# A change to a kernel

A Trainium2 kernel in Tile for eight cores. Each change is traced through the code before it is run; then its result is given, and at the end why.

## The reference

~~~python
import numpy as np
import jax
import jax.numpy as jnp
def _softmax(x, axis=-1):
    return jax.nn.softmax(x, axis=axis)
def _gelu(x):
    return jax.nn.gelu(x, approximate=True)
def _silu(x):
    return jax.nn.silu(x)
def _sigmoid(x):
    return jax.nn.sigmoid(x)
def _layernorm(x, axis=-1, eps=1e-05):
    m = jnp.mean(x, axis=axis, keepdims=True)
    v = jnp.var(x, axis=axis, keepdims=True)
    return (x - m) / jnp.sqrt(v + eps)
def _scatter_add(tgt, idx, src, axis=0):
    return tgt.at[idx].add(src)
def _segment_sum(src, seg, n):
    return jax.ops.segment_sum(src, seg, n)
kernel_name = 'mk_cond_seq_d1_seqx_r2_440f1b'
def setup_float32(seed: int=0):
    np.random.seed(seed)
    _w = jnp.asarray
    def _rec_inputs():
        import jax
        import jax.numpy as jnp
        _rk = jax.random.key(0)
        x = 1.648e-05 + 1 * jax.random.normal(jax.random.fold_in(_rk, 1), (8, 512, 576), jnp.float32)
        _lenS = 512 - jax.random.randint(jax.random.fold_in(_rk, 7), (8,), 0, max(1, 512 // 4) + 1, jnp.int32)
        _lenS2 = 512 - jax.random.randint(jax.random.fold_in(_rk, 8), (8,), 0, max(1, 512 // 4) + 1, jnp.int32)
        cond_1152 = 0.00914911 + 1.00357 * jax.random.normal(jax.random.fold_in(_rk, 11), (8, 576), jnp.float32)
        return (x, cond_1152)
    x, cond_1152 = _rec_inputs()
    def _L0_cond_setup():
        import math
        import jax, jax.numpy as jnp
        import numpy as np
        B, T, D = (8, 512, 576)
        H = 16
        E = 4
        EPS = 1e-06
        def _layer_norm(x):
            mu = jnp.mean(x, axis=-1, keepdims=True)
            var = jnp.mean(jnp.square(x - mu), axis=-1, keepdims=True)
            return (x - mu) * jax.lax.rsqrt(var + EPS)
        def _modulate(x, shift, scale):
            return x * (1.0 + scale) + shift
        def _attention(y, qkv_w, qkv_b, out_w, out_b):
            b, t, d = y.shape
            hd = d // H
            qkv = y @ qkv_w + qkv_b
            q, k, v = jnp.split(qkv, 3, axis=-1)
            q = q.reshape(b, t, H, hd).transpose(0, 2, 1, 3)
            k = k.reshape(b, t, H, hd).transpose(0, 2, 1, 3)
            v = v.reshape(b, t, H, hd).transpose(0, 2, 1, 3)
            scores = jnp.einsum('bhqd,bhkd->bhqk', q, k) / math.sqrt(hd)
            attn = jax.nn.softmax(scores, axis=-1)
            out = jnp.einsum('bhqk,bhkd->bhqd', attn, v)
            out = out.transpose(0, 2, 1, 3).reshape(b, t, d)
            return out @ out_w + out_b
        key = jax.random.key(0)
        ks = jax.random.split(key, 12)
        std = 0.02
        return {'x': jax.random.normal(ks[0], (B, T, D), dtype=jnp.float32), 'c': jax.random.normal(ks[1], (B, D), dtype=jnp.float32), 'qkv_w': jax.random.normal(ks[2], (D, 3 * D), dtype=jnp.float32) * std, 'qkv_b': jnp.zeros((3 * D,), dtype=jnp.float32), 'out_w': jax.random.normal(ks[3], (D, D), dtype=jnp.float32) * std, 'out_b': jnp.zeros((D,), dtype=jnp.float32), 'w1': jax.random.normal(ks[4], (D, E * D), dtype=jnp.float32) * std, 'b1': jnp.zeros((E * D,), dtype=jnp.float32), 'w2': jax.random.normal(ks[5], (E * D, D), dtype=jnp.float32) * std, 'b2': jnp.zeros((D,), dtype=jnp.float32), 'ada_w': jax.random.normal(ks[6], (D, 6 * D), dtype=jnp.float32) * std, 'ada_b': jnp.zeros((6 * D,), dtype=jnp.float32)}
    _L0_cond_all = _L0_cond_setup()
    _L0_cond_in = {k: v for k, v in _L0_cond_all.items() if k in ('qkv_w', 'qkv_b', 'out_w', 'out_b', 'w1', 'b1', 'w2', 'b2', 'ada_w', 'ada_b')}
    del _L0_cond_all
    return {'x': x, 'cond_1152': cond_1152, 'L0_cond_qkv_w': _L0_cond_in['qkv_w'], 'L0_cond_qkv_b': _L0_cond_in['qkv_b'], 'L0_cond_out_w': _L0_cond_in['out_w'], 'L0_cond_out_b': _L0_cond_in['out_b'], 'L0_cond_w1': _L0_cond_in['w1'], 'L0_cond_b1': _L0_cond_in['b1'], 'L0_cond_w2': _L0_cond_in['w2'], 'L0_cond_b2': _L0_cond_in['b2'], 'L0_cond_ada_w': _L0_cond_in['ada_w'], 'L0_cond_ada_b': _L0_cond_in['ada_b']}
def reference_float32(x, cond_1152, L0_cond_qkv_w, L0_cond_qkv_b, L0_cond_out_w, L0_cond_out_b, L0_cond_w1, L0_cond_b1, L0_cond_w2, L0_cond_b2, L0_cond_ada_w, L0_cond_ada_b):
    import jax
    import jax.numpy as jnp
    def _L0_cond_ref(x, c, qkv_w, qkv_b, out_w, out_b, w1, b1, w2, b2, ada_w, ada_b):
        import math
        import jax, jax.numpy as jnp
        import numpy as np
        B, T, D = (8, 512, 576)
        H = 16
        E = 4
        EPS = 1e-06
        def _layer_norm(x):
            mu = jnp.mean(x, axis=-1, keepdims=True)
            var = jnp.mean(jnp.square(x - mu), axis=-1, keepdims=True)
            return (x - mu) * jax.lax.rsqrt(var + EPS)
        def _modulate(x, shift, scale):
            return x * (1.0 + scale) + shift
        def _attention(y, qkv_w, qkv_b, out_w, out_b):
            b, t, d = y.shape
            hd = d // H
            qkv = y @ qkv_w + qkv_b
            q, k, v = jnp.split(qkv, 3, axis=-1)
            q = q.reshape(b, t, H, hd).transpose(0, 2, 1, 3)
            k = k.reshape(b, t, H, hd).transpose(0, 2, 1, 3)
            v = v.reshape(b, t, H, hd).transpose(0, 2, 1, 3)
            scores = jnp.einsum('bhqd,bhkd->bhqk', q, k) / math.sqrt(hd)
            attn = jax.nn.softmax(scores, axis=-1)
            out = jnp.einsum('bhqk,bhkd->bhqd', attn, v)
            out = out.transpose(0, 2, 1, 3).reshape(b, t, d)
            return out @ out_w + out_b
        mods = (jax.nn.silu(c) @ ada_w + ada_b)[:, None, :]
        m0, m1, m2, m3, m4, m5 = jnp.split(mods, 6, axis=-1)
        y = _modulate(_layer_norm(x), m0, m1)
        x = x + m2 * _attention(y, qkv_w, qkv_b, out_w, out_b)
        y = _modulate(_layer_norm(x), m3, m4)
        y = jax.nn.gelu(y @ w1 + b1, approximate=True)
        x = x + m5 * (y @ w2 + b2)
        return x
    x = _L0_cond_ref(x, cond_1152, L0_cond_qkv_w, L0_cond_qkv_b, L0_cond_out_w, L0_cond_out_b, L0_cond_w1, L0_cond_b1, L0_cond_w2, L0_cond_b2, L0_cond_ada_w, L0_cond_ada_b)
    return x
_drawn_inputs = setup_float32
def setup_float32(seed=0):
    import zlib
    import numpy as np
    out = dict(_drawn_inputs(seed))
    spreads = {'L0_cond_qkv_b': (0.0, 0.574),
     'L0_cond_out_b': (0.0, 0.1),
     'L0_cond_b1': (0.0, 0.452),
     'L0_cond_b2': (0.0, 0.286),
     'L0_cond_ada_b': (0.0, 0.1)}
    factors = {}
    for name, (base, spread) in spreads.items():
        noise = np.random.default_rng([zlib.crc32(name.encode()), seed]).standard_normal(out[name].shape)
        drawn = base * np.exp(spread * noise) if base else spread * noise
        out[name] = jnp.asarray(drawn.astype(out[name].dtype))
    for name, factor in factors.items():
        out[name] = (out[name] * factor).astype(out[name].dtype)
    return out
def setup_inputs():
    return {k: jnp.asarray(v).astype(jnp.bfloat16) for k, v in setup_float32(0).items()}
def reference(**inputs):
    out = reference_float32(**{k: v.astype(jnp.float32) for k, v in inputs.items()})
    return jax.tree.map(lambda v: v.astype(jnp.bfloat16), out)
~~~

## The kernel

This version passes the check below.

~~~python
import contextlib
from concourse import bass, mybir
from concourse.masks import make_identity
from concourse.libnrt import PhysicalAddress
from concourse.replica_groups import get_dma_mask_from_physical, logical_to_physical_core_id
BF = mybir.dt.bfloat16
F32 = mybir.dt.float32
I32 = mybir.dt.int32
AX = mybir.AxisListType.X
ACT = mybir.ActivationFunctionType
ALU = mybir.AluOpType
B, T, D, H, HD, E = 8, 512, 576, 16, 36, 4
F = E * D
EPS = 1e-6
KC = [(112 * i, 112) for i in range(4)] + [(448, 128)]
NT = T // 128
NM = F // 128
LIMIT = 70.0 * 6.0
def input_shard_spec():
    ax = ("core_a", "core_b", "hbm")
    return {"x": (ax, None, None), "cond_1152": (ax, None)}
def kernel(tc, ins, outs):
    nc = tc.nc
    x, c = ins["x"], ins["cond_1152"]
    qkv_w, qkv_b = ins["L0_cond_qkv_w"], ins["L0_cond_qkv_b"]
    out_w, out_b = ins["L0_cond_out_w"], ins["L0_cond_out_b"]
    w1, b1 = ins["L0_cond_w1"], ins["L0_cond_b1"]
    w2, b2 = ins["L0_cond_w2"], ins["L0_cond_b2"]
    ada_w, ada_b = ins["L0_cond_ada_w"], ins["L0_cond_ada_b"]
    out = outs[0]
    def row_ap(src, offset, dims):
        a = src[:].copy()
        return bass.AP(tensor=a.tensor, offset=a.offset + offset, ap=[list(d) for d in dims])
    with (
        tc.sbuf_pool(name="w", bufs=1) as wp,
        tc.sbuf_pool(name="act", bufs=1) as ap_,
        tc.sbuf_pool(name="p", bufs=5) as pp,
        tc.sbuf_pool(name="tmp", bufs=2) as tp,
        contextlib.ExitStack() as banks,
    ):
        def psum(ns, np_):
            banks.close()
            return (
                banks.enter_context(tc.psum_pool(name="ps_s", bufs=ns)),
                banks.enter_context(tc.psum_pool(name="ps_p", bufs=np_)),
            )
        pss, psp = psum(2, 4)
        identf = wp.tile([128, 128], F32, name="identf")
        make_identity(nc, identf[:])
        nc.scalar.preload_act_table_set("natural_log_exp_and_others")
        vec1 = wp.tile([32, 128], BF, name="vec1")
        vec2 = wp.tile([64, 128], BF, name="vec2")
        nc.vector.memset(vec1[:], 0.0)
        nc.vector.memset(vec2[:], 0.0)
        xt = wp.tile([128, NT, D], BF, name="xt")
        ada01 = wp.tile([128, 5, 2 * D], BF, name="ada01", tag="ada01")
        ada25 = wp.tile([128, 5, 4 * D], BF, name="ada25", tag="big")
        wqkv = wp.tile([128, 5, 3 * D], BF, name="wqkv", tag="wqkv")
        wo = wp.tile([128, 5, D], BF, name="wo")
        w1s = wp.tile([128, 5, F], BF, name="w1s")
        w2s = wp.tile([128, NM, D], BF, name="w2s")
        b2r = wp.tile([128, D], BF, name="b2r")
        b25 = wp.tile([128, 2, D], BF, name="b25")
        def load_kc(dst, src, c0, c1, eng, d0=None):
            e0 = c0 if d0 is None else d0
            e1 = e0 + c1 - c0
            eng.dma_start(out=dst[:112, 0:4, e0:e1], in_=src[0:448, c0:c1].rearrange("(k p) c -> p k c", p=112))
            eng.dma_start(out=dst[:, 4, e0:e1], in_=src[448:576, c0:c1])
        xv = x[0].rearrange("(p t) d -> p t d", t=NT)
        nc.sync.dma_start(out=xt[:, 0:2, :], in_=xv[:, 0:2, :])
        nc.scalar.dma_start(out=vec1[10:15, :], in_=row_ap(c, 0, [(112, 5), (1, 128)]))
        nc.sync.dma_start(out=vec1[0:10, :], in_=row_ap(ada_b, 0, [(D, 2), (112, 5), (1, 128)]))
        load_kc(ada01, ada_w, 0, 2 * D, nc.sync)
        nc.sync.dma_start(out=xt[:, 2:4, :], in_=xv[:, 2:4, :])
        for n in range(2):
            nc.gpsimd.dma_start(
                out=vec2[33 + 4 * n : 37 + 4 * n, :].rearrange("j (g d) -> j g d", g=4),
                in_=row_ap(qkv_b, n * D, [(144, 4), (36, 4), (1, 32)]),
            )
        qb = wp.tile([33, 2 * D], BF, name="qb")
        nc.gpsimd.dma_start(out=qb[32:33, :], in_=row_ap(qkv_b, 0, [(2 * D, 1), (1, 2 * D)]))
        nc.gpsimd.dma_start(out=vec2[0:18, :], in_=row_ap(b1, 0, [(128, NM), (1, 128)]))
        nc.gpsimd.dma_start(out=vec2[18:23, :], in_=row_ap(qkv_b, 2 * D, [(112, 5), (1, 128)]))
        nc.gpsimd.dma_start(out=vec2[44:64, :], in_=row_ap(ada_b, 2 * D, [(D, 4), (112, 5), (1, 128)]))
        for c0, c1 in ((0, 288), (D, D + 288), (288, D), (D + 288, 2 * D), (2 * D, 3 * D)):
            load_kc(wqkv, qkv_w, c0, c1, nc.sync)
        load_kc(ada25, ada_w, 2 * D, 6 * D, nc.sync, 0)
        nc.sync.dma_start(out=b25[:], in_=row_ap(ada_b, 2 * D, [(0, 128), (3 * D, 2), (1, D)]))
        load_kc(wo, out_w, 0, D, nc.sync)
        nc.sync.dma_start(out=wo[112:113, 0, :], in_=row_ap(out_b, 0, [(D, 1), (1, D)]))
        nc.sync.dma_start(out=b2r[:], in_=row_ap(b2, 0, [(0, 128), (1, D)]))
        nc.sync.dma_start(out=w2s[:], in_=w2[:, :].rearrange("(k p) c -> p k c", p=128))
        load_kc(w1s, w1, 0, F, nc.sync)
        ident = wp.tile([128, 128], BF, name="ident")
        gm = wp.tile([128, 4], F32, name="gm")
        jm = wp.tile([128, 4], F32, name="jm")
        sm = wp.tile([128, 4], F32, name="sm")
        qm = wp.tile([128, 1], F32, name="qm")
        perm = wp.tile([128, 128], BF, name="perm")
        ones = wp.tile([128, 1], F32, name="ones")
        nhalf = wp.tile([128, 1], F32, name="nhalf")
        epsb = wp.tile([128, 1], F32, name="epsb")
        vT1 = wp.tile([128, 32], F32, name="vT1")
        vT2 = wp.tile([128, 64], F32, name="vT2")
        yT = ap_.tile([128, 5, T], BF, name="yT", tag="yT")
        qT = ap_.tile([128, 5, T], BF, name="qT", tag="qT")
        kT = ap_.tile([128, 8, T], BF, name="kT", tag="kT")
        V = ap_.tile([128, NT, H, HD + 1], BF, name="V", tag="V")
        qam = wp.tile([128, 5], F32, name="qam")
        kam = wp.tile([128, 5], F32, name="kam")
        wx = wp.tile([128, 5, 128], BF, name="wx")
        xb = ap_.tile([128, NT, D], F32, name="xb")
        scb = wp.tile([128, 5, 128], BF, name="scb")
        b2m = wp.tile([128, D], F32, name="b2m")
        attn = ap_.tile([128, NT, H, HD], BF, name="attn")
        atn = attn[:].rearrange("p t h d -> p t (h d)")
        x2 = ap_.tile([128, NT, D], F32, name="x2")
        aT = ap_.tile([128, 5, T], BF, name="aT")
        y2T = ap_.tile([128, 5, T], BF, name="y2T", tag="yT")
        ET = mybir.EngineType
        order = lambda: tc.manual_schedule(engines={ET.PE, ET.Activation, ET.DVE, ET.Pool})
        def mods_mm(name, pair, ka, kb, ps=None):
            if ps is None:
                ps = psp.tile([128, 10], F32, name=name + "_ps", tag="p")
            for kk in range(ka, kb):
                kn = KC[kk][1]
                for n, m in enumerate(pair):
                    for ci, (c0, _) in enumerate(KC):
                        src = ada01 if m < 2 else ada25
                        col = (m if m < 2 else m - 2) * D + c0
                        nc.tensor.matmul(
                            ps[:, n * 5 + ci : n * 5 + ci + 1],
                            src[:kn, kk, col : col + 128],
                            sc[:kn, kk : kk + 1],
                            start=kk == 0 and n == 0 and ci == 0,
                            stop=kk == 4,
                            skip_group_check=True,
                        )
            return ps
        def mods_add(name, ps, bias):
            r = wp.tile([128, 10], F32, name=name)
            nc.vector.tensor_add(r[:], ps[:], bias)
            nc.vector.tensor_scalar_add(r[:, 5:10], r[:, 5:10], 1.0)
            return r
        def mods_row(r, n, hf):
            ps = psp.tile([128, 288], F32, name="mrow_ps", tag="p")
            sl = slice(hf * 288, hf * 288 + 288)
            for kk, (k0, kn) in enumerate(KC):
                c0 = 3 * n * D + hf * 288
                nc.tensor.matmul(ps[:], scb[:kn, kk, :], ada25[:kn, kk, c0 : c0 + 288], start=kk == 0, stop=kk == 4)
            nc.vector.tensor_add(r[:, sl], ps[:], b25[:, n, sl])
        def ln_stats(src, name):
            st = tp.tile([128, 2, 6], F32, name=name + "_st")
            for hf in range(2):
                nc.vector.bn_stats(st[:, hf, :], src[:, hf * 288 : hf * 288 + 288])
            mv = tp.tile([128, 2], F32, name=name + "_mv")
            nc.vector.bn_aggr(mv[:], st[:])
            return mv
        def ln_norm(src, t, mv, rs, name):
            xn = ap_.tile([128, D], BF, name=f"{name}_xn{t}", tag=f"xn{t}")
            nc.vector.tensor_scalar(xn[:], src, mv[:, 0:1], rs[:], ALU.subtract, ALU.mult)
            return xn
        def affine(eng, dst, src, mul, add):
            if eng == 0:
                nc.vector.tensor_scalar(dst, src, mul, add, ALU.mult, ALU.add)
            else:
                nc.scalar.activation(dst, src, ACT.Identity, bias=add, scale=mul)
        with order():
            nc.gpsimd.memset(ones[:], 1.0)
            nc.gpsimd.memset(nhalf[:], -0.5)
            nc.gpsimd.memset(epsb[:], EPS)
            for n in range(2):
                nc.gpsimd.tensor_copy(
                    vec2[32:33, :].rearrange("p (g n j d) -> p n g j d", g=4, n=2, j=4)[:, n],
                    qb[32:33, n * D : n * D + D].rearrange("p (j g d) -> p g j d", j=4, g=4)[:, :, :, 32:36],
                )
            nc.vector.tensor_copy(ident[:], identf[:])
            nc.vector.reduce_sum(gm[:], identf[:].rearrange("p (g r) -> p g r", g=4), axis=AX)
            for j in range(4):
                nc.vector.reduce_sum(jm[:, j : j + 1], identf[:].rearrange("p (g r) -> p g r", g=4)[:, :, 4 * j : 4 * j + 4], axis=mybir.AxisListType.XY)
            nc.vector.reduce_sum(sm[:], identf[:].rearrange("p (g r) -> p r g", g=4)[:, 16:20, :], axis=AX)
            nc.vector.reduce_sum(qm[:], jm[:], axis=AX)
            mvs, rss, xns = [], [], []
            ypair = [[None, None], [None, None]]
            def ln1_a(t):
                mv = ln_stats(xt[:, t, :], f"ln1{t}")
                lv = tp.tile([128, 1], F32, name=f"lv{t}")
                nc.scalar.activation(lv[:], mv[:, 1:2], ACT.Ln, bias=epsb[:])
                rs = tp.tile([128, 1], F32, name=f"rs{t}")
                nc.scalar.activation(rs[:], lv[:], ACT.Exp, scale=-0.5)
                mvs.append(mv)
                rss.append(rs)
            def ln1_b(t):
                xn = ln_norm(xt[:, t, :], t, mvs[t], rss[t], "ln1")
                if t % 2 == 0:
                    ypair[t // 2] = [psp.tile([128, 4, 256], BF, name=f"yps{t}{j}", tag="p") for j in range(2)]
                for kk, (k0, kn) in enumerate(KC):
                    nc.tensor.transpose(ypair[t // 2][kk % 2][:kn, kk // 2, t % 2 * 128 : t % 2 * 128 + 128], xn[:, k0 : k0 + kn], ident[:])
            v_ps = psp.tile([128, 32], BF, name="v_ps", tag="p")
            nc.tensor.transpose(v_ps[:], vec1[:], ident[:32, :32])
            def y_evac(half):
                for kk, (k0, kn) in enumerate(KC):
                    affine(kk % 2, yT[:kn, kk, half * 256 : half * 256 + 256], ypair[half][kk % 2][:kn, kk // 2, :], m01[:kn, 5 + kk : 6 + kk], m01[:kn, kk : kk + 1])
            ln1_a(0)
            ln1_a(1)
            nc.vector.tensor_copy(vT1[:], v_ps[:])
            cT = vT1[:, 10:15]
            sig = wp.tile([128, 5], F32, name="sig")
            nc.scalar.activation(sig[:], cT, ACT.Exp, scale=-1.0)
            ln1_b(0)
            nc.vector.tensor_scalar_add(sig[:], sig[:], 1.0)
            nc.vector.reciprocal(sig[:], sig[:])
            sc = wp.tile([128, 5], BF, name="sc")
            nc.vector.tensor_mul(sc[:], sig[:], cT)
            ln1_b(1)
            m01 = mods_add("m01", mods_mm("m01", (0, 1), 0, 5), vT1[:, 0:10])
            y_evac(0)
            def heads_mm(ps, col, kk, cols):
                kn = KC[kk][1]
                for g in range(4):
                    c0 = col + HD * g
                    nc.tensor.matmul(ps[32 * g : 32 * g + 32, cols], wqkv[:kn, kk, c0 : c0 + 32], yT[:kn, kk, cols], start=kk == 0, stop=kk == 4)
            def qk_half(half, cols, pss_):
                for kk in range(5):
                    for col, ps in zip(cols, pss_):
                        heads_mm(ps, col, kk, slice(half * 256, half * 256 + 256))
            qps = pss.tile([128, 2, T], F32, name="qps", tag="s")
            kps = pss.tile([128, 2, T], F32, name="kps", tag="s")
            qps = [qps[:, j, :] for j in range(2)]
            kps = [kps[:, j, :] for j in range(2)]
            qk_half(0, (0, 144), qps)
            ln1_a(2)
            ln1_a(3)
            qk_half(0, (D, D + 144), kps)
            ln1_b(2)
            ln1_b(3)
            y_evac(1)
            qk_half(1, (0, 144), qps)
            qk_half(1, (D, D + 144), kps)
            v2_ps = psp.tile([128, 64], BF, name="v2_ps", tag="p")
            nc.tensor.transpose(v2_ps[:], vec2[:], ident[:64, :64])
            nc.vector.tensor_copy(vT2[:], v2_ps[:])
            nc.gpsimd.memset(perm[:], 0.0)
            pv4 = perm[:].rearrange("p (g r) -> p g r", g=4)
            nc.gpsimd.tensor_copy(pv4[:, :, 0:16], identf[:].rearrange("p (g r) -> p g r", g=4)[:, :, 16:32])
            for n in range(2):
                for kk, (k0, kn) in enumerate(KC):
                    nc.gpsimd.tensor_copy(
                        wx[:kn, kk, :].rearrange("p (g n j d) -> p n g j d", g=4, n=2, j=4)[:, n],
                        wqkv[:kn, kk, n * D : n * D + D].rearrange("p (j g d) -> p g j d", j=4, g=4)[:, :, :, 32:36],
                    )
            nc.gpsimd.memset(V[:, :, :, HD : HD + 1], 1.0)
            nc.gpsimd.tensor_copy(scb[:], sc[:].unsqueeze(2).broadcast_to([128, 5, 128]))
            nc.gpsimd.memset(aT[96:128, 0, :], 1.0)
            def proj(lhs_of):
                ps = psp.tile([128, T], F32, name="proj", tag="p")
                for kk, (k0, kn) in enumerate(KC):
                    nc.tensor.matmul(ps[:], lhs_of(kk, kn), yT[:kn, kk, :], start=kk == 0, stop=kk == 4)
                return ps
            def heads_proj(col):
                ps = psp.tile([128, T], F32, name="hproj", tag="p")
                for kk in range(5):
                    heads_mm(ps, col, kk, slice(0, T))
                return ps
            def absmax(dst, src, eng=nc.vector):
                eng.tensor_reduce(dst, src, AX, ALU.max, apply_absolute_value=True)
            def q_tile(j, ps=None):
                if ps is None:
                    ps = heads_proj(144 * j)
                nc.scalar.activation(qT[:, j, :], ps[:], ACT.Identity, bias=vT2[:, 33 + j : 34 + j])
                absmax(qam[:, j : j + 1], qT[:, j, :])
            def k_tile(j, ps=None):
                if ps is None:
                    ps = heads_proj(D + 144 * j)
                nc.scalar.activation(kT[:, j, :], ps[:], ACT.Identity, bias=vT2[:, 37 + j : 38 + j])
                absmax(kam[:, j : j + 1], kT[:, j, :])
            ex = wp.tile([128, T], BF, name="ex")
            kx = wp.tile([128, T], BF, name="kx")
            def extras():
                ps = proj(lambda kk, kn: wx[:kn, kk, :])
                nc.scalar.activation(ex[:], ps[:], ACT.Identity, bias=vT2[:, 32:33])
                nc.vector.tensor_scalar_mul(qT[:, 4, :], ex[:], qm[:])
            def extras_k():
                ps = psp.tile([128, T], F32, name="kxps", tag="p")
                nc.tensor.matmul(ps[:], perm[:], ex[:], start=True, stop=True)
                nc.vector.tensor_copy(kx[:], ps[:])
            def v_tile(t, hf):
                ps = psp.tile([128, 288], F32, name="vps", tag="p")
                for kk, (k0, kn) in enumerate(KC):
                    c0 = 2 * D + hf * 288
                    nc.tensor.matmul(ps[:], yT[:kn, kk, t * 128 : t * 128 + 128], wqkv[:kn, kk, c0 : c0 + 288], start=kk == 0, stop=kk == 4)
                dst, src = V[:, t, 8 * hf : 8 * hf + 8, 0:HD], ps[:].rearrange("p (h d) -> p h d", d=HD)
                if hf == 0 or t < 2:
                    nc.scalar.copy(dst, src)
                else:
                    nc.vector.tensor_copy(dst, src)
            q_tile(0, qps[0])
            q_tile(1, qps[1])
            k_tile(0, kps[0])
            k_tile(1, kps[1])
            q_tile(2)
            k_tile(2)
            q_tile(3)
            k_tile(3)
            with tc.block():
                tc.mark_branch_hint_location("guard", hint=0, engines=[ET.PE])
            extras()
            v_tile(0, 0)
            extras_k()
            absmax(qam[:, 4:5], qT[:, 4, :])
            absmax(kam[:, 4:5], kx[:])
            qk = wp.tile([128, 5], F32, name="qk")
            nc.vector.tensor_mul(qk[:], qam[:], kam[:])
            qkx = wp.tile([128, 4], F32, name="qkx")
            nc.vector.tensor_scalar_mul(qkx[:], jm[:], qk[:, 4:5])
            nc.vector.tensor_add(qkx[:], qkx[:], qk[:, 0:4])
            qkm = wp.tile([128, 4, 4], F32, name="qkm")
            nc.vector.tensor_mul(
                qkm[:], qkx[:].unsqueeze(1).broadcast_to([128, 4, 4]), gm[:].unsqueeze(2).broadcast_to([128, 4, 4])
            )
            for j in range(4):
                nc.vector.tensor_scalar(kT[:, 4 + j, :], kx[:], jm[:, j : j + 1], sm[:, j : j + 1], ALU.mult, ALU.add)
            v_tile(1, 0)
            v_tile(2, 0)
            v_tile(3, 0)
            bound_ps = psp.tile([1, 16], F32, name="bound_ps", tag="p")
            nc.tensor.matmul(bound_ps[:], ones[:], qkm[:].rearrange("p g j -> p (g j)"), start=True, stop=True)
            bound = wp.tile([1, 1], F32, name="bound")
            nc.vector.reduce_max(bound[:], bound_ps[:], axis=AX)
            safe = wp.tile([1, 1], I32, name="safe")
            nc.vector.tensor_scalar(safe[:], bound[:], LIMIT, None, ALU.is_le)
            v_tile(0, 1)
            v_tile(1, 1)
            safe_r = nc.values_load(
                safe[:], engines=[ET.PE, ET.DVE], min_val=0, max_val=1,
                skip_runtime_bounds_check_because="a comparison gives 0 or 1",
            )
            with tc.If(safe_r < 1, label="guard"):
                mx = tp.tile([128, 128], BF, name="mx")
                nc.vector.memset(mx[:], 0.0)
                for qt in range(NT):
                    sl = slice(qt * 128, qt * 128 + 128)
                    for j in range(4):
                        for g in range(4):
                            gs = slice(32 * g, 32 * g + 32)
                            ps = psp.tile([128, T], F32, name="srow", tag="p")
                            nc.tensor.matmul(ps[:], qT[gs, j, sl], kT[gs, j, :], start=True, stop=False)
                            nc.tensor.matmul(ps[:], qT[gs, 4, sl], kT[gs, 4 + j, :], start=False, stop=True)
                            col = 32 * g + 16 + j
                            nc.vector.tensor_reduce(mx[:, col : col + 1], ps[:], AX, ALU.max, negate=True)
                    mps = psp.tile([128, 128], BF, name="mps", tag="p")
                    nc.tensor.transpose(mps[:], mx[:], ident[:])
                    nc.vector.tensor_add(qT[:, 4, sl], qT[:, 4, sl], mps[:])
        m2 = wp.tile([128, D], BF, name="m2")
        m5 = wp.tile([128, D], BF, name="m5")
        hT = wp.tile([128, NM, T], BF, name="hT", tag="big")
        fin = ap_.tile([128, NT, D], BF, name="fin", tag="V")
        rA = wp.tile([128, 2, 7, D], BF, name="rA", tag="wqkv")
        rB = ap_.tile([128, 7, D], BF, name="rB", tag="kT")
        rC = wp.tile([128, 7, D], BF, name="rC", tag="ada01")
        recv = [rA[:, 0], rA[:, 1], rB, rC]
        def scores(j, half, kp):
            P = pp.tile([128, 4, 2, 256], BF, name="P")
            ss = [pss.tile([128, 2, 2, 256], F32, name="s") for _ in range(2)]
            qs = slice(half * 256, half * 256 + 256)
            for k2 in range(2):
                ks = slice((2 * kp + k2) * 128, (2 * kp + k2) * 128 + 128)
                for kj, qj in ((j, j), (4 + j, 4)):
                    for g in range(4):
                        gs = slice(32 * g, 32 * g + 32)
                        nc.tensor.matmul(ss[g // 2][:, g % 2, k2, :], kT[gs, kj, ks], qT[gs, qj, qs], start=qj == j, stop=qj == 4)
            for pr in range(2):
                nc.scalar.activation(P[:, 2 * pr : 2 * pr + 2], ss[pr][:], ACT.Exp, scale=1.0 / 6.0)
            return P
        def pv(u, half, Ps):
            o = psp.tile([128, 2, 2, HD + 1], F32, name="o", tag="p")
            for hh in range(2):
                for qt in range(2):
                    for kt in range(NT):
                        P = Ps[kt // 2]
                        nc.tensor.matmul(o[:, qt, hh, :], P[:, 2 * (u % 2) + hh, kt % 2, qt * 128 : qt * 128 + 128], V[:, kt, 2 * u + hh, :], start=kt == 0, stop=kt == 3)
            rz = tp.tile([128, 2, 2, 1], F32, name="rz")
            nc.vector.reciprocal(rz[:], o[:, :, :, HD : HD + 1])
            nc.vector.tensor_mul(attn[:, 2 * half : 2 * half + 2, 2 * u : 2 * u + 2, :], o[:, :, :, 0:HD], rz[:].broadcast_to([128, 2, 2, HD]))
        def attn_T(half, kks):
            for kk in kks:
                k0, kn = KC[kk]
                ps = psp.tile([128, 256], BF, name="aps", tag="p")
                for j in range(2):
                    nc.tensor.transpose(ps[:kn, j * 128 : j * 128 + 128], atn[:, 2 * half + j, k0 : k0 + kn], ident[:])
                nc.vector.tensor_scalar_add(aT[:kn, kk, half * 256 : half * 256 + 256], ps[:kn, :], vT2[:kn, 18 + kk : 19 + kk])
        def out_proj(t, hf):
            ps = psp.tile([128, 288], F32, name="ops", tag="p")
            sl = slice(hf * 288, hf * 288 + 288)
            for kk, (k0, kn) in enumerate(KC):
                rn = kn + 1 if kk == 0 else kn
                nc.tensor.matmul(ps[:], aT[:rn, kk, t * 128 : t * 128 + 128], wo[:rn, kk, sl], start=kk == 0, stop=kk == 4)
            nc.vector.tensor_add(x2[:, t, sl], ps[:], xt[:, t, sl])
        xn2 = {}
        def ln2a(t):
            mv = ln_stats(x2[:, t, :], f"ln2{t}")
            rs = tp.tile([128, 1], F32, name=f"rs{t}")
            nc.gpsimd.tensor_scalar_add(rs[:], mv[:, 1:2], EPS)
            nc.gpsimd.tensor_tensor(rs[:], rs[:], nhalf[:], ALU.pow)
            xn2[t] = (mv, rs)
        def ln2b(t):
            mv, rs = xn2[t]
            xn2[t] = ln_norm(x2[:, t, :], t, mv, rs, "ln2")
        def res2(t):
            nc.gpsimd.tensor_add(xb[:, t, :], x2[:, t, :], b2m[:])
        def y2_T(half, kks):
            for kk in kks:
                k0, kn = KC[kk]
                ps = psp.tile([128, 256], BF, name="yps2", tag="p")
                for j in range(2):
                    nc.tensor.transpose(ps[:kn, j * 128 : j * 128 + 128], xn2[2 * half + j][:, k0 : k0 + kn], ident[:])
                affine(0, y2T[:kn, kk, half * 256 : half * 256 + 256], ps[:kn, :], m34[:kn, 5 + kk : 6 + kk], m34[:kn, kk : kk + 1])
        def w1_tile(half, j):
            mts = range(4 * j, min(4 * j + 4, NM))
            cs = slice(half * 256, half * 256 + 256)
            ps = pss.tile([128, 4, 256], F32, name="hps", tag="s")
            for mt in mts:
                for kk, (k0, kn) in enumerate(KC):
                    nc.tensor.matmul(ps[:, mt % 4, :], w1s[:kn, kk, mt * 128 : mt * 128 + 128], y2T[:kn, kk, cs], start=kk == 0, stop=kk == 4)
            for mt in mts:
                nc.scalar.activation(hT[:, mt, cs], ps[:, mt % 4, :], ACT.Gelu_apprx_tanh, bias=vT2[:, mt : mt + 1])
        COLS = [[(0, 288), (288, 288)]] * 3 + [[(0, 288), (288, 288)]]
        def w2_tile(t, c0, cn):
            sl = slice(c0, c0 + cn)
            ps = psp.tile([128, cn], F32, name="fps", tag="p")
            for mt in range(NM):
                nc.tensor.matmul(ps[:], hT[:, mt, t * 128 : t * 128 + 128], w2s[:, mt, sl], start=mt == 0, stop=mt == NM - 1)
            nc.vector.tensor_add(fin[:, t, sl], ps[:], xb[:, t, sl])
        def scale_wo():
            for kk, (k0, kn) in enumerate(KC):
                rn = kn + 1 if kk == 0 else kn
                nc.vector.tensor_mul(wo[:rn, kk, :], wo[:rn, kk, :], m2[:rn, :])
        def scale_w2(a, b, eng=nc.vector):
            for mt in range(a, b):
                eng.tensor_mul(w2s[:, mt, :], w2s[:, mt, :], m5[:])
        def fill(step):
            nonlocal m34, mps
            if step < 2:
                mods_row(m5, 1, step)
            elif step < 4:
                mods_row(m2, 0, step - 2)
            elif step < 6:
                v_tile(step - 2, 1)
            if step == 2:
                nc.gpsimd.tensor_mul(b2m[:], m5[:], b2r[:])
                scale_w2(7, 18, nc.gpsimd)
            if step == 4:
                scale_wo()
            if 5 <= step < 12:
                scale_w2(step - 5, step - 4)
            if step == 6:
                mps = mods_mm("m34", (3, 4), 0, 2)
            if step == 7:
                mods_mm("m34", (3, 4), 2, 4, mps)
                attn_T(0, (0,))
            if step == 8:
                m34 = mods_add("m34", mods_mm("m34", (3, 4), 4, 5, mps), vT2[:, 49:59])
                attn_T(0, (1, 2))
            if step == 9:
                attn_T(0, (3,))
            if step == 10:
                attn_T(0, (4,))
                out_proj(0, 0)
            if step == 11:
                out_proj(0, 1)
                ln2a(0)
            if step == 12:
                out_proj(1, 0)
            if step == 13:
                out_proj(1, 1)
                ln2a(1)
                ln2b(0)
                attn_T(1, (0,))
            if step == 14:
                ln2b(1)
                res2(0)
                res2(1)
                attn_T(1, (1,))
            if step == 15:
                y2_T(0, (0, 1, 2, 3, 4))
        m34 = mps = None
        pss, psp = psum(3, 2)
        with order():
            prev = Ps = None
            for step in range(16):
                half, j, kp = step // 8, step // 2 % 4, step % 2
                if kp == 0:
                    prev, Ps = Ps, []
                Ps.append(scores(j, half, kp))
                fill(step)
                if prev is not None:
                    pj, ph = (j - 1, half) if j else (3, half - 1)
                    pv(2 * pj + kp, ph, prev)
        pss, psp = psum(2, 4)
        with order():
            pv(6, 1, Ps)
            attn_T(1, (2,))
            w1_tile(0, 0)
            pv(7, 1, Ps)
            w1_tile(0, 1)
            attn_T(1, (3, 4))
            w1_tile(0, 2)
            out_proj(2, 0)
            out_proj(2, 1)
            ln2a(2)
            out_proj(3, 0)
            out_proj(3, 1)
            ln2a(3)
            ln2b(2)
            ln2b(3)
            res2(2)
            res2(3)
            w1_tile(0, 3)
            w1_tile(0, 4)
            for c0, cn in COLS[0]:
                w2_tile(0, c0, cn)
            y2_T(1, (0, 1, 2, 3, 4))
            for t in range(1, 4):
                if t == 2:
                    for j in range(5):
                        w1_tile(1, j)
                for c0, cn in COLS[t]:
                    w2_tile(t, c0, cn)
        ov = out.rearrange("b (p t) d -> b p t d", t=NT)
        pieces = [(0, 0, D), (1, 0, D)] + [(t, c0, cn) for t in (2, 3) for c0, cn in COLS[t]]
        with tc.collective(replica_groups=[list(range(8))], shared_outs=[rA[:], rB[:], rC[:]], sems=len(pieces)) as cc:
            for arm in tc.SwitchCoreId([ET.Pool, ET.SP], n=128):
                r = arm.logical % 8
                tgt = PhysicalAddress.from_phys(logical_to_physical_core_id(arm.logical - r), arm.pa.node_id)
                mask_ = get_dma_mask_from_physical(arm.pa.phys, tgt.phys)
                if r == 0:
                    cc.wait_entry_barrier(synchronizes=[])
                    n = 0
                    for s in range(1, 8):
                        sp = logical_to_physical_core_id(arm.logical + s)
                        n += bin(get_dma_mask_from_physical(sp, arm.pa.phys)).count("1")
                for i, (t, c0, cn) in enumerate(pieces):
                    cs = slice(c0, c0 + cn)
                    if r:
                        cc.remote_dma(recv[t][:, r - 1, cs], fin[:, t, cs], remote_sem=cc.sems[i], pid=tgt.pnc, routing_id=tgt.rid, dma_engine_mask=mask_)
                    else:
                        cc.wait_inc(cc.sems[i], n, acquire=[recv[t][:, :, cs]])
                        nc.sync.dma_start(out=ov[0, :, t, cs], in_=fin[:, t, cs])
                        nc.sync.dma_start(out=ov[1:8, :, t, cs].rearrange("b p d -> p b d"), in_=recv[t][:, :, cs])
~~~

## The check

Each version is built for the chip and then run in the instruction-level simulator with its race detector on. The run must end, and the outputs must be finite and agree with the reference within bounds. A version can fail by a data race, a semaphore race, a deadlock, NaN or inf, wrong values, a read of memory that it has not written, or a refusal by the build. The simulator fills memory that was never written with NaN and refuses most reads of bytes that still belong to an earlier tile. Tile gives a tile its slot at its first write; tiles of one tag take their slots in the order in which the code first writes them, while other ready work may be reordered; a deadlock over slots is found when the kernel is built.

## Change 1, to the kernel above

~~~diff
--- before.py
+++ after.py
@@ -298,17 +298,16 @@
             q_tile(1, qps[1])
             k_tile(0, kps[0])
             k_tile(1, kps[1])
+            extras()
             q_tile(2)
+            extras_k()
             k_tile(2)
+            absmax(qam[:, 4:5], qT[:, 4, :])
+            absmax(kam[:, 4:5], kx[:])
             q_tile(3)
             k_tile(3)
             with tc.block():
                 tc.mark_branch_hint_location("guard", hint=0, engines=[ET.PE])
-            extras()
-            v_tile(0, 0)
-            extras_k()
-            absmax(qam[:, 4:5], qT[:, 4, :])
-            absmax(kam[:, 4:5], kx[:])
             qk = wp.tile([128, 5], F32, name="qk")
             nc.vector.tensor_mul(qk[:], qam[:], kam[:])
             qkx = wp.tile([128, 4], F32, name="qkx")
@@ -318,8 +317,7 @@
             nc.vector.tensor_mul(
                 qkm[:], qkx[:].unsqueeze(1).broadcast_to([128, 4, 4]), gm[:].unsqueeze(2).broadcast_to([128, 4, 4])
             )
-            for j in range(4):
-                nc.vector.tensor_scalar(kT[:, 4 + j, :], kx[:], jm[:, j : j + 1], sm[:, j : j + 1], ALU.mult, ALU.add)
+            v_tile(0, 0)
             v_tile(1, 0)
             v_tile(2, 0)
             v_tile(3, 0)
@@ -331,6 +329,8 @@
             nc.vector.tensor_scalar(safe[:], bound[:], LIMIT, None, ALU.is_le)
             v_tile(0, 1)
             v_tile(1, 1)
+            for j in range(4):
+                nc.vector.tensor_scalar(kT[:, 4 + j, :], kx[:], jm[:, j : j + 1], sm[:, j : j + 1], ALU.mult, ALU.add)
             safe_r = nc.values_load(
                 safe[:], engines=[ET.PE, ET.DVE], min_val=0, max_val=1,
                 skip_runtime_bounds_check_because="a comparison gives 0 or 1",
@@ -383,12 +383,14 @@
             nc.vector.reciprocal(rz[:], o[:, :, :, HD : HD + 1])
             nc.vector.tensor_mul(attn[:, 2 * half : 2 * half + 2, 2 * u : 2 * u + 2, :], o[:, :, :, 0:HD], rz[:].broadcast_to([128, 2, 2, HD]))
         def attn_T(half, kks):
-            for kk in kks:
+            ps = psp.tile([128, 4, 256], BF, name="aps", tag="p")
+            for n, kk in enumerate(kks):
                 k0, kn = KC[kk]
-                ps = psp.tile([128, 256], BF, name="aps", tag="p")
                 for j in range(2):
-                    nc.tensor.transpose(ps[:kn, j * 128 : j * 128 + 128], atn[:, 2 * half + j, k0 : k0 + kn], ident[:])
-                nc.vector.tensor_scalar_add(aT[:kn, kk, half * 256 : half * 256 + 256], ps[:kn, :], vT2[:kn, 18 + kk : 19 + kk])
+                    nc.tensor.transpose(ps[:kn, n, j * 128 : j * 128 + 128], atn[:, 2 * half + j, k0 : k0 + kn], ident[:])
+            for n, kk in enumerate(kks):
+                kn = KC[kk][1]
+                nc.vector.tensor_scalar_add(aT[:kn, kk, half * 256 : half * 256 + 256], ps[:kn, n, :], vT2[:kn, 18 + kk : 19 + kk])
         def out_proj(t, hf):
             ps = psp.tile([128, 288], F32, name="ops", tag="p")
             sl = slice(hf * 288, hf * 288 + 288)
@@ -409,12 +411,14 @@
         def res2(t):
             nc.gpsimd.tensor_add(xb[:, t, :], x2[:, t, :], b2m[:])
         def y2_T(half, kks):
-            for kk in kks:
+            ps = psp.tile([128, 4, 256], BF, name="yps2", tag="p")
+            for n, kk in enumerate(kks):
                 k0, kn = KC[kk]
-                ps = psp.tile([128, 256], BF, name="yps2", tag="p")
                 for j in range(2):
-                    nc.tensor.transpose(ps[:kn, j * 128 : j * 128 + 128], xn2[2 * half + j][:, k0 : k0 + kn], ident[:])
-                affine(0, y2T[:kn, kk, half * 256 : half * 256 + 256], ps[:kn, :], m34[:kn, 5 + kk : 6 + kk], m34[:kn, kk : kk + 1])
+                    nc.tensor.transpose(ps[:kn, n, j * 128 : j * 128 + 128], xn2[2 * half + j][:, k0 : k0 + kn], ident[:])
+            for n, kk in enumerate(kks):
+                kn = KC[kk][1]
+                affine(0, y2T[:kn, kk, half * 256 : half * 256 + 256], ps[:kn, n, :], m34[:kn, 5 + kk : 6 + kk], m34[:kn, kk : kk + 1])
         def w1_tile(half, j):
             mts = range(4 * j, min(4 * j + 4, NM))
             cs = slice(half * 256, half * 256 + 256)
@@ -431,58 +435,59 @@
             for mt in range(NM):
                 nc.tensor.matmul(ps[:], hT[:, mt, t * 128 : t * 128 + 128], w2s[:, mt, sl], start=mt == 0, stop=mt == NM - 1)
             nc.vector.tensor_add(fin[:, t, sl], ps[:], xb[:, t, sl])
-        def scale_wo():
-            for kk, (k0, kn) in enumerate(KC):
-                rn = kn + 1 if kk == 0 else kn
-                nc.vector.tensor_mul(wo[:rn, kk, :], wo[:rn, kk, :], m2[:rn, :])
+        def scale_wo(kk):
+            rn = KC[kk][1] + (1 if kk == 0 else 0)
+            nc.vector.tensor_mul(wo[:rn, kk, :], wo[:rn, kk, :], m2[:rn, :])
         def scale_w2(a, b, eng=nc.vector):
             for mt in range(a, b):
                 eng.tensor_mul(w2s[:, mt, :], w2s[:, mt, :], m5[:])
         def fill(step):
-            nonlocal m34, mps
+            nonlocal m34
             if step < 2:
                 mods_row(m5, 1, step)
             elif step < 4:
                 mods_row(m2, 0, step - 2)
             elif step < 6:
                 v_tile(step - 2, 1)
+            elif step == 6:
+                m34 = mods_add("m34", mods_mm("m34", (3, 4), 0, 5), vT2[:, 49:59])
+            elif step == 7:
+                attn_T(0, (0, 1))
+            elif step == 8:
+                attn_T(0, (2,))
+            elif step == 9:
+                attn_T(0, (3,))
+            elif step == 10:
+                attn_T(0, (4,))
+            elif step == 11:
+                out_proj(0, 1)
+            elif step == 12:
+                out_proj(1, 1)
+            elif step == 13:
+                attn_T(1, (0, 1))
+            elif step == 15:
+                y2_T(0, (0, 1, 2))
+        def post(step):
             if step == 2:
                 nc.gpsimd.tensor_mul(b2m[:], m5[:], b2r[:])
                 scale_w2(7, 18, nc.gpsimd)
-            if step == 4:
-                scale_wo()
-            if 5 <= step < 12:
-                scale_w2(step - 5, step - 4)
-            if step == 6:
-                mps = mods_mm("m34", (3, 4), 0, 2)
-            if step == 7:
-                mods_mm("m34", (3, 4), 2, 4, mps)
-                attn_T(0, (0,))
-            if step == 8:
-                m34 = mods_add("m34", mods_mm("m34", (3, 4), 4, 5, mps), vT2[:, 49:59])
-                attn_T(0, (1, 2))
-            if step == 9:
-                attn_T(0, (3,))
+            if 4 <= step < 9:
+                scale_wo(step - 4)
+            if step in (3, 4, 6, 8, 9, 13, 14):
+                k = (3, 4, 6, 8, 9, 13, 14).index(step)
+                scale_w2(k, k + 1)
             if step == 10:
-                attn_T(0, (4,))
                 out_proj(0, 0)
             if step == 11:
-                out_proj(0, 1)
+                out_proj(1, 0)
                 ln2a(0)
             if step == 12:
-                out_proj(1, 0)
-            if step == 13:
-                out_proj(1, 1)
                 ln2a(1)
                 ln2b(0)
-                attn_T(1, (0,))
-            if step == 14:
+            if step == 13:
                 ln2b(1)
                 res2(0)
                 res2(1)
-                attn_T(1, (1,))
-            if step == 15:
-                y2_T(0, (0, 1, 2, 3, 4))
         m34 = mps = None
         pss, psp = psum(3, 2)
         with order():
@@ -496,8 +501,10 @@
                 if prev is not None:
                     pj, ph = (j - 1, half) if j else (3, half - 1)
                     pv(2 * pj + kp, ph, prev)
+                post(step)
         pss, psp = psum(2, 4)
         with order():
+            y2_T(0, (3, 4))
             pv(6, 1, Ps)
             attn_T(1, (2,))
             w1_tile(0, 0)
@@ -519,7 +526,8 @@
             w1_tile(0, 4)
             for c0, cn in COLS[0]:
                 w2_tile(0, c0, cn)
-            y2_T(1, (0, 1, 2, 3, 4))
+            y2_T(1, (0, 1, 2))
+            y2_T(1, (3, 4))
             for t in range(1, 4):
                 if t == 2:
                     for j in range(5):
~~~

### Trace

1. The hunks, in the diff's order.
- `extras()` and `extras_k()` move up between the q and k tiles. They touch `ex`, `qT[:, 4]`, `kx` and psp tag "p". The two extra `absmax` calls move with them.
- `v_tile(0, 0)` moves after the `qkm` product. The four `kT[:, 4 + j, :]` writes move below `v_tile(1, 1)`.
- `attn_T` takes one `[128, 4, 256]` BF tile per call, indexed by `n`. It does all transposes first, then all evacuations.
- `y2_T` gets the same reshaping.
- `scale_wo` takes one `kk`. `fill` is rescheduled, and a new `post(step)` runs after `pv`.
- The step loop calls `post(step)`. `y2_T(0, (3, 4))` moves into the last block, and `y2_T(1, ...)` splits in two.

2. Moved extras. Does every input exist by then? `wx`, `perm`, `vT2` and `qm` are written above `q_tile(0, qps[0])`, and `yT` by `y_evac(0)` and `y_evac(1)`. `extras` writes `ex` and `qT[:, 4, :]`, and `extras_k` writes `kx` before `absmax(kam[:, 4:5], kx[:])`. `qk` reads all five columns of `qam` and `kam`. Columns 0 to 3 come from `q_tile` and `k_tile` 0 to 3, all above it. Nothing here is read early.

3. Moved `kT[:, 4 + j, :]` writes. The readers are the guard's second matmul and `scores`, both still below. `kx`, `jm` and `sm` are written earlier. The bound uses `kam` and not `kT[:, 4:8]`, so its value is unchanged.

4. PSUM size of the new tiles. 4 x 256 x 2 bytes = 2048 bytes, one bank. In the step loop `psum(3, 2)` holds three `s` tiles of 2 x 2 x 256 x 4 = 4096 bytes, which is 6 banks, plus 2 banks for "p", giving 8. In the last block `psum(2, 4)` gives 4 + 4 = 8. The largest `n` is 2, under 4.

5. Several transposes in one bank. Could a later one harm an earlier one? The Trainium skill, in "PSUM — Partial Sum Buffer", says that a transpose of 2-byte elements clears the bank's written bits but not its data, never accumulates, and is right where runs are even and start on 4-byte boundaries. Each run here is 128 elements at an offset of n x 512 + j x 256 bytes, so earlier data stays. All evacuations follow all transposes in the traced order, and Tile tracks same-bank pairs.

6. Slots of tag "p" in the loop. Each call of `mods_row`, `v_tile`, `mods_mm`, `attn_T`, `out_proj` and `y2_T` takes one tile, and its DVE reader follows before the next function's tile. `pv` takes one `o`, read by `reciprocal` and `tensor_mul`. Two buffers suffice and no cycle is visible.

7. Scaling order. `m5` is written in `fill(0)` and `fill(1)`, and `post(2)` reads it. The Pool scales chunks 7 to 17. The tuple of seven steps gives k = 0 to 6, each chunk once. `m2` is complete in `fill(3)`. `scale_wo(0)` to `scale_wo(4)` run at posts 4 to 8, before `out_proj(0, 0)` at post 10. All 18 chunks and 5 row blocks are covered once.

8. `m34`. `mods_mm("m34", (3, 4), 0, 5)` starts with `start` at kk 0, n 0, ci 0 only, then `mods_add` reads it within step 6. Its first user is `y2_T` at fill 15. `mps` is no longer needed outside, and `post` assigns no outer name.

9. Which `attn` columns exist when `attn_T` runs? `pv(u, half, ...)` writes heads 2u and 2u+1, thus columns 72u to 72u+72. It runs after `fill(step)`.
- Step 2: pv(0, 0). Step 6 (j = 3, kp = 0): pv(4, 0), columns up to 360.
- Fill 7 reads `KC[0]` and `KC[1]`, columns 0 to 224. These are covered.
- Fill 8 reads 224 to 336 after pv(5, 0), up to 432. Fill 9 reads 336 to 448 after pv(6, 0), up to 504. Fill 10 reads 448 to 576 after pv(7, 0), up to 576. All are covered.

10. The same for half 1.
- Step 10 (half 1, j 1, kp 0): pv(0, 1), columns 0 to 72.
- Step 11: pv(1, 1), up to 144.
- Step 12 (j 2, kp 0): `pj` = 1, pv(2, 1), columns 144 to 216.
- Fill 13 is `attn_T(1, (0, 1))`. For kk = 1, `k0, kn` = 112, 112, so `atn[:, 2 * half + j, k0 : k0 + kn]` reads columns 112 to 224 of token tiles 2 and 3.
- Columns 216 to 224 are the first eight of head 6, written by pv(3, 1). That call comes at step 13 after `fill(step)`.

11. Does anything else write those bytes first? `attn` is allocated once from `ap_` with its own tag, and its only writer is the `tensor_mul` in `pv`. Half 0 writes token tiles 0 and 1 only, through `2 * half : 2 * half + 2`. So `attn[:, 2:4, 6, 0:8]` has had no write. The earlier code did kk 1 at step 14, after pv(3, 1). Could scheduling rescue it? Dependencies follow traced order, so the later write waits for the read, and `order()` also keeps PE order. The read meets unwritten bytes on every schedule.

12. Consequence. The transpose reads unwritten NaN into the PSUM tile, `tensor_scalar_add` would put it in `aT[104:112, 1, 256:512]`, and nothing rewrites it, since the later half-1 calls cover kk 2, 3 and 4. `out_proj(2, ...)` and `out_proj(3, ...)` would carry NaN on. The unwritten read precedes that.

13. Remaining places. `out_proj(0, 0)` at post 10 follows all five kk of half 0. `ln2a(0)` at post 11 follows `out_proj(0, 1)` at fill 11. `out_proj(1, 0)` and `out_proj(1, 1)` precede `ln2a(1)`. `ln2b(0)` and `ln2b(1)` precede `y2_T(0, (0, 1, 2))` at fill 15, and `y2_T(0, (3, 4))` precedes `w1_tile(0, 0)`. `y2_T(1, ...)` in two calls covers all kk before `w1_tile(1, j)`. No second fault appears.

14. Weighing. Only one fault stands: fill 13 transposes eight columns of head 6 before pv(3, 1) has produced them. It is certain on every schedule. NaN downstream would be its consequence, and the first thing met should be the read of never-written memory. The forecast is a failure by G.

Verdict before the run: it reads memory that it has not written, or goes out of bounds (chance of passing: 3 in 100).

### Result

The version produced NaN or inf.

~~~text
concourse.bass_interp.WorkerFailure: Worker process crashed during simulation: 1 (exit code 1), 2 (exit code 1), 3 (exit code 1), 4 (exit code 1), 5 (exit code 1), 6 (exit code 1), 7 (exit code 1), 8 (exit code 1)
Worker 1 raised bass_rust.NonfiniteError: aps_1691 has 2048 nan elements, 7.142857142857142%
(The other workers' errors are in this exception's `raised`, and on stderr.)
~~~

## Trying a fix

Steps 10 and 11 of the trace found this. The message counts 2048 NaN in `aps_1691`: 8 partitions times 256 columns. At 7.142857 percent the read holds 28672 elements, 112 times 256, which is the evacuation of `KC[1]` with head 6's eight missing columns.

~~~diff
--- before.py
+++ after.py
@@ -464,5 +464,5 @@
             elif step == 12:
                 out_proj(1, 1)
-            elif step == 13:
+            elif step == 14:
                 attn_T(1, (0, 1))
             elif step == 15:
~~~

`fill(14)` follows pv(3, 1) of step 13, so columns 0 to 288 of both token tiles are written before the paired transpose reads 0 to 224. Step 14 had no other work in `fill`, and the call still takes one "p" tile whose readers precede the `o` of `pv`. The first user, `out_proj(2, 0)`, stays later. The new risk is small; what remains is a fault in the last block, which the stopped run never reached. Chance of passing: 92 in 100.

The patched version passed the check.

The pass bears out the cause and shows no further fault in the simulator; the patched version was not run on a chip. The patch cures the fault by putting the paired transposes after `pv(3, 1)`, and keeps the single PSUM tile, of whose four slices this call uses two. It gives up the place of kk = 0 in `fill(13)`, although its columns, 0 to 112, were ready there. The printed code shows no other place to mend.

## Why change 1 failed

The deciding rule comes from the code: `attn_T` may read only columns of `attn` that earlier `pv` calls have written, 72 columns per call, and within a step `pv` runs after `fill(step)`. The kernel before the change did kk = 1 of half 1 at step 14, which protected it.

A chip would be harmed too (not run): leftover bytes would enter `aT`, and `out_proj(2, ...)` and `out_proj(3, ...)` consume them.

The trace in hindsight. The forecast of a failure was right, but the kind of failure predicted was not the one reported. Step 10 decided it with its column count, and step 12 followed the NaN to the right `aT` rows.

Step 14 is false in "the first thing met should be the read of never-written memory": the run ended on NaN elements in `aps`, and reported no refused read of `attn`. NaN was named there only as a later consequence.

The other numbers recount correctly, among them 8 banks in both pool layouts and 7 + 11 = 18 scaled chunks. The patched version bears out steps 2 to 8 and 13 for the simulator, since it keeps those moves, though no run tested any of them alone.

To carry over. When a read is moved to an earlier step of a software-pipelined loop, or grouped with an earlier one, compare the last column it reads with the last column produced by calls that precede it in traced order, counting whether the producer runs before or after the filler within a step.
